# A change to a kernel

A Trainium2 kernel in raw Bass. Each change is traced through the code before it is run; then its result is given, and at the end why.

## The inputs

The reference program's inputs, by name, type and shape:

~~~text
x: float32 [64, 256, 256]
ctx_1024: float32 [64, 120, 256]
g_xattn: float32 [2]
g_ffn: float32 [2]
L0_xattn_Wq: float32 [1024, 256]
L0_xattn_Wk: float32 [1024, 256]
L0_xattn_Wv: float32 [1024, 256]
L0_xattn_Wo: float32 [256, 1024]
L0_xattn_bo: float32 [256]
L0_ffn_gate_w: float32 [256, 8]
L0_ffn_gate_b: float32 [8]
L0_ffn_expert_w: float32 [8, 256, 256]
L0_ffn_expert_b: float32 [8, 256]
L1_xattn_wq: float32 [256, 256]
L1_xattn_bq: float32 [256]
L1_xattn_wk: float32 [256, 256]
L1_xattn_bk: float32 [256]
L1_xattn_wv: float32 [256, 256]
L1_xattn_bv: float32 [256]
L1_xattn_wo: float32 [256, 256]
L1_xattn_bo: float32 [256]
L1_ffn_router_indices: int32 [512, 2]
L1_ffn_routing_weights: float32 [512, 8]
L1_ffn_gate_up_proj: float32 [8, 256, 512]
L1_ffn_gate_up_proj_bias: float32 [8, 512]
L1_ffn_down_proj: float32 [8, 256, 256]
L1_ffn_down_proj_bias: float32 [8, 256]
~~~

## The kernel

This version passes the check below. Parts that the changes do not touch are left out, as marked.

~~~python
from contextlib import ExitStack
import concourse.bass as bass
from concourse import mybir
F32 = mybir.dt.float32
F32R = mybir.dt.float32r
I32 = mybir.dt.int32
ALU = mybir.AluOpType
ACT = mybir.ActivationFunctionType
AX_X = mybir.AxisListType.X
P = 128
B, S, D = 64, 256, 256
NK = 120
T = S // P
KD = D // P
H = 16
DH0, DH1 = 64, 16
INNER = H * DH0
NPAIR = H // 2
QUADS = H // 4
HR1 = 32 // DH1
HPM = P // DH1
ROWS4 = 4
NE = 8
NTOK = 512
TT = NTOK // P
EPS = 1e-5
THRESHOLD = 0.1
SWIGLU_ALPHA, LIMIT = 1.702, 7.0
SCALE0, SCALE1 = DH0 ** -0.5, DH1 ** -0.5
ORDER = (
    ("x_st", 0), ("n_load", 0), ("z_hi", 1), ("n_stat", 0), ("y_ffn", 0), ("y_k", 0), ("y_ffn", 1), ("y_v", 0),
    ("z_out", 0), ("x_pv", 0), ("x_mul", 0), ("y_ffn", 2), ("x_pv", 1), ("n_norm", 0), ("y_ffn", 3), ("x_st", 1),
    ("x_pv", 2), ("x_mul", 1), ("x_hi", 0), ("x_mul", 2), ("x_hi", 1), ("y_ffn", 4), ("x_pv", 3), ("y_ffn", 5),
    ("x_mul", 3), ("x_hi", 2), ("x_pv", 4), ("x_mul", 4), ("x_hi", 3), ("x_hi", 4), ("y_ffn", 6), ("x_pv", 5),
    ("y_ffn", 7), ("y_stat3", 0), ("n_ctx", 0), ("n_tr", 0), ("y_norm3", 0), ("x_mul", 5), ("n_k", 0), ("x_pv", 6),
    ("y_tr3", 0), ("p_load", 0), ("x_hi", 5), ("n_k", 1), ("x_pv", 7), ("x_mul", 6), ("x_hi", 6), ("x_mul", 7),
    ("y_q", 0), ("x_hi", 7), ("n_v", 0), ("y_res", 0), ("x_out", 0), ("y_max", 0), ("x_out", 1), ("x_out", 2),
    ("y_max", 1), ("x_out", 3), ("n_res", 0), ("p_stat", 0), ("y_maxt", 0), ("n_q", 0), ("n_q", 1), ("y_maxt", 1),
    ("p_norm", 0), ("n_q", 2), ("n_max", 0), ("n_q", 3), ("p_tr2", 0), ("y_st", 0), ("n_max", 1), ("n_max", 2),
    ("p_gate", 0), ("n_max", 3), ("n_maxt", 0), ("p_lg", 0), ("y_st", 1), ("n_maxt", 1), ("y_pv", 0), ("p_wt", 0),
    ("y_mul", 0), ("y_pv", 1), ("n_v", 1), ("p_eb", 0), ("y_mul", 1), ("y_hi", 0), ("p_ctx", 0),
)
AHEAD = {"n": 1, "x": 0, "p": 0, "y": -1, "z": -2}
FILLS = ("n_ctx", "n_tr", "n_k", "n_v", "n_q", "n_max", "n_maxt", "p_tr2", "p_gate", "p_lg", "p_ctx", "p_wt", "p_eb",
         "x_pv", "z_out", "y_pv", "y_k", "y_v", "y_ffn", "y_tr3", "y_q", "y_max", "y_maxt")
NG = 4
def ring_jobs():
    jobs = []
    for name, k in ORDER:
        if name in FILLS:
            each = {"n_max": 2, "y_max": ROWS4}.get(name, 1)
            jobs += [(name, each * k + o) for o in range(each)]
    return jobs
JOBS = ring_jobs()
BANK = {job: at % NG for at, job in enumerate(JOBS)}
def fills(bank, j):
    return [job for job in JOBS if BANK[job] == bank and 0 <= j + AHEAD[job[0][0]] < B]
BEFORE = [{j: sum(len(fills(bank, u)) for u in range(-1, j)) for j in range(-1, B + 2)} for bank in range(NG)]
X_K, X_V, X_Q, X_MAX, X_MAXT = ([(name, c) for c in range(n)] for name, n in (
    ("n_k", 2), ("n_v", 2), ("n_q", 4), ("n_max", 8), ("n_maxt", 2)))
X_CTX, X_TR, Y_TR2, Y_GATE, Y_LG, Y_CTX, Y_WT, Y_EB, Y_K, Y_V, Y_TR3, Y_Q = ((name, 0) for name in (
    "n_ctx", "n_tr", "p_tr2", "p_gate", "p_lg", "p_ctx", "p_wt", "p_eb", "y_k", "y_v", "y_tr3", "y_q"))
X_PV, Y_PV, Y_OUT = [("x_pv", p) for p in range(NPAIR)], [("y_pv", m) for m in range(KD)], ("z_out", 0)
Y_FFN, Y_MAX, Y_MAXT = ([(name, j) for j in range(n)] for name, n in (("y_ffn", 8), ("y_max", 8), ("y_maxt", 2)))
def steps(x, y, n, p, z):
    batch = {"x": x, "y": y, "n": n, "p": p, "z": z}
    return [(name, k, batch[name[0]]) for name, k in ORDER if batch[name[0]] is not None]
class Signal:
    def __init__(self, sem, per):
        self.sem, self.per = sem, per
    def wait(self, eng, i, k):
        value = i * self.per + k
        if isinstance(value, int) and value <= 0:
            return
        eng.wait_ge(self.sem, value)
class Ring:
    def __init__(self, banks, filled, emptied):
        self.banks, self.filled, self.emptied = banks, filled, emptied
    def bank(self, job):
        return self.banks[BANK[job]]
    def count(self, i, job):
        bank, ahead = BANK[job], AHEAD[job[0][0]]
        j = i - ahead if isinstance(i, int) else 2
        mine = fills(bank, j)
        value = BEFORE[bank][j] + mine.index(job) + 1
        return value if isinstance(i, int) else i * len(mine) + (value - (2 + ahead) * len(mine))
    def reached(self, eng, sems, job, value):
        if not isinstance(value, int) or value > 0:
            eng.wait_ge(sems[BANK[job]], value)
    def to_fill(self, eng, i, job, *used):
        jobs = job if isinstance(job, list) else [job]
        for job in jobs:
            self.reached(eng, self.emptied, job, self.count(i, job) - 1)
        self.all_empty(eng, i, [u for u in used if BANK[u] not in [BANK[job] for job in jobs]])
    def full(self, eng, i, job):
        self.reached(eng, self.filled, job, self.count(i, job))
    def empty(self, eng, i, job):
        self.reached(eng, self.emptied, job, self.count(i, job))
    def all_empty(self, eng, i, jobs):
        for bank in range(NG):
            last = [job for job in jobs if BANK[job] == bank]
            if last:
                self.empty(eng, i, max(last, key=lambda job: (-AHEAD[job[0][0]], JOBS.index(job))))
    def has_filled(self, ins, job):
        ins.then_inc(self.filled[BANK[job]], 1)
    def has_emptied(self, ins, job):
        ins.then_inc(self.emptied[BANK[job]], 1)
def flamingo_stack(nc, x, ctx, gates, wq, wk, wv, wo, bo, gate_b, ew, eb, w1, w1k, w1v, bqkv1, bo1,
                   router_idx, router_w, gu, gu_b, dn, dn_b, out):
    es = ExitStack()
    with es:
        def sb(name, shape, dt=F32):
            return es.enter_context(nc.sbuf_tensor(name, shape, dt))
        def pb(name):
            return es.enter_context(nc.psum_tensor(name, [P, 512], F32))
        def sem(name):
            return es.enter_context(nc.semaphore(name))
        def signal(name, per=1):
            return Signal(sem(name), per)
        def pair(name, shape):
            return sb(name + "_hi", shape, F32R), sb(name + "_lo", shape, F32R)
# ... lines 122 to 125 left out
        wk_s, wv_s = sb("wk_s", [P, KD, INNER]), sb("wv_s", [P, KD, INNER])
        w1k_s, w1v_s = sb("w1k_s", [P, KD, D]), sb("w1v_s", [P, KD, D])
        eb3 = sb("eb3", [P, D], F32R)
        stage = (wk_s, wv_s)
        def w1q_s(n):
            return w1_s[n][:, 0:KD * D].rearrange("p (k n) -> p k n", k=KD)
        def w1o_s(n):
            return w1_s[n][:, KD * D:2 * KD * D].rearrange("p (k n) -> p k n", k=KD)
        gate_s = pair("gate", [P, KD, P])
        ident = sb("ident", [P, P])
        ident_r, ident_y = sb("ident_r", [P, NPAIR], F32R), sb("ident_y", [P, KD * HR1], F32R)
        own_head, own_row = sb("own_head", [P, HPM]), sb("own_row", [P, HR1])
        tg = sb("tg", [P, 4])
        bo_tg, bo1_tg = sb("bo_tg", [P, D]), sb("bo1_tg", [P, D])
        gate_b_s = sb("gate_b_s", [NE, 1])
        bqkv1_s = sb("bqkv1_s", [P, 3, KD])
        neg_half, eps = sb("neg_half", [P, TT]), sb("eps", [P, T])
        x_in = sb("x_in", [P, T, D])
        x_res = sb("x_res", [P, T, D])
        x_st6, x_mv, x_rstd = sb("x_st6", [P, T, 6]), sb("x_mv", [P, T, 2]), sb("x_rstd", [P, 2, T])
        xT = pair("xT", [P, KD, S])
        q = pair("q", [P, NPAIR, S])
        kT = pair("kT", [P, NPAIR, NK])
        kmx, half = sb("kmx", [P, NPAIR, 2, NK], F32R), sb("half", [P, 2])
        vx = sb("vx", [P, H, P])
        x_nm, x_nmT = sb("x_nm", [P, T, P]), sb("x_nmT", [P, S], F32R)
        xn = sb("xn", [P, T, D])
        ctx_in, ctxT = sb("ctx_in", [NK, D]), sb("ctxT", [P, KD, NK])
        prob = sb("prob", [NK, 2, 2, 2, S])
        an, inv = sb("an", [P, 3, S]), sb("inv", [64, 2, 2 * S])
        x1 = sb("x1", [P, T, D])
        y_st6, y_mv, y_rstd = sb("y_st6", [P, T, 6]), sb("y_mv", [P, T, 2]), sb("y_rstd", [P, 2, T])
        yT = pair("yT", [P, KD, S])
        lg_w, lg_n, lgT = sb("lg_w", [P, T, P]), sb("lg_n", [P, 4, T]), sb("lgT", [P, S])
        lg = lg_w[:, :, 0:NE]
        wT = sb("wT", [P, S], F32R)
        q1 = pair("q1", [P, KD, S])
        k1 = pair("k1", [P, KD, NK])
        kbd1 = pair("kbd1", [P, KD, HR1, NK])
        vx1 = sb("vx1", [P, H * P])
        turned, y_an, y_sums = sb("turned", [P, HR1, S // 32, 32]), sb("y_an", [P, S // 32, HR1, DH1]), sb("y_sums", [P, HR1, S // 32])
        y_nm, y_nmT = sb("y_nm", [P, T, P]), sb("y_nmT", [P, S], F32R)
        y_x3 = sb("y_x3", [P, T, D])
        eb_s = y_x3[:, 0, :]
        vx1_rows = vx1[:, 0:2 * H * DH1].rearrange("p (h c) -> p h c", c=2 * DH1)
        g_banks = [pb(f"g{n}") for n in range(NG)]
        xg, yg = g_banks[0:2], g_banks[2:4]
        scores = es.enter_context(nc.psum_tensor("scores", [P, ROWS4, 512], F32))
        pv = [scores[:, 2, :], scores[:, 3, :]]
        stage_in = [sem("stage_in0"), sem("stage_in1")]
        small_in = sem("small_in")
        last_in = sem("last_in")
        split_hi, split_lo = sem("split_hi"), sem("split_lo")
        gate_zeroed = sem("gate_zeroed")
        tanh_done, const_done, setup_done = sem("tanh_done"), sem("const_done"), sem("setup_done")
        ring = Ring(g_banks, [sem(f"filled{n}") for n in range(NG)], [sem(f"emptied{n}") for n in range(NG)])
        x_loaded, ctx_loaded, ctx1_loaded = (signal("x_loaded", 16), signal("ctx_loaded", 16),
                                             signal("ctx1_loaded", 16))
        x_stats, x_rs, x_resd, x_normed = (signal("x_stats", 2), signal("x_rs", 2), signal("x_resd"),
                                           signal("x_normed"))
        x_hi = signal("x_hi", 7)
        x_kmx = signal("x_kmx", 2)
        x_scored, x_probs = signal("x_scored", QUADS), signal("x_probs", QUADS)
        x_logged = signal("x_logged", NPAIR)
        x_recip = signal("x_recip", NPAIR)
        x_out_in, x_made = signal("x_out_in"), signal("x_made")
        x_attn_hi, x_attn_lo = signal("x_attn_hi", NPAIR), signal("x_attn_lo", NPAIR)
        y_stats, y_rs, y_resd, y_normed = (signal("y_stats", 4), signal("y_rs", 4), signal("y_resd"),
                                           signal("y_normed", 2))
        y_hi, y_kmask = signal("y_hi", 4), signal("y_kmask", 1)
        y_gated, y_exp, y_wt_hi = signal("y_gated", 9), signal("y_exp"), signal("y_wt_hi")
        y_acc = signal("y_acc", NE)
        y_scored, y_probs = signal("y_scored", KD), signal("y_probs", QUADS)
        y_turned, y_attn = signal("y_turned", 4), signal("y_attn", 2)
        y_attn_hi, y_attn_lo = signal("y_attn_hi", 2), signal("y_attn_lo", 2)
        y_stored = signal("y_stored", 16)
        m_in, m_zeroed, m_gu_in, m_dn_in = sem("m_in"), sem("m_zeroed"), [sem(f"m_gu_in{r}") for r in range(2)], [sem(f"m_dn_in{r}") for r in range(2)]
        (m_norm, m_rs, m_coef, m_tr, m_trc, m_up, m_gate, m_upc, m_sig, m_inter, m_down, m_acc, m_stored, m_glu) = (
# ... lines 204 to 206 left out
        out_rows = out.rearrange("b (t p) d -> b p t d", p=P)
        def flat(a):
            return a.rearrange("p k n -> p (k n)")
        wv_f, wk_f = flat(wv_s[:]), flat(wk_s[:])
# ... lines 211 to 219 left out
        M_COEF = 1 + 3 * TT
# ... lines 221 to 224 left out
        block = es.enter_context(nc.Block())
        def run(eng, table):
            def one(*batches):
                for name, k, i in steps(*batches):
                    if name in table:
                        table[name](i, k)
            one(None, None, 0, None, None)
            one(0, None, 1, 0, None)
            one(1, 0, 2, 1, None)
            one(2, 1, 3, 2, 0)
            with eng.Fori(3, B - 1) as i:
                one(i, i - 1, i + 1, i, i - 2)
            one(B - 1, B - 2, None, B - 1, B - 3)
            one(None, B - 1, None, None, B - 2)
            one(None, None, None, None, B - 1)
# ... lines 240 to 242 left out
        NSPLIT = len(splits)
        def staged(n):
            return flat(stage[n % 2][:])[:, 0:splits[n][0].shape[1]]
        EB_ROWS = (0, 32, 64)
        SMALL = 16 * 11
        ZEROED, CONST = 10, 13
        SET_UP = 6
        @block.sync
        def _(sp):
            for n in range(NSPLIT):
# ... lines 253 to 255 left out
                if n == 0:
# ... lines 257 to 261 left out
                    for r in EB_ROWS:
                        sp.dma_start(eb_s[r:r + NE, :], eb).then_inc(small_in, 16)
            sp.dma_start(w1k_s[:], w1k).then_inc(last_in, 16)
            sp.dma_start(w1v_s[:], w1v).then_inc(last_in, 16)
            sp.wait_ge(split_lo, NSPLIT)
            sp.dma_start(wk_s[:], wk).then_inc(last_in, 16)
            sp.dma_start(wv_s[:], wv).then_inc(last_in, 16)
            def y_out(i, _):
                ring.empty(sp, i, Y_OUT)
                sp.dma_start(out_rows[i], y_x3[:]).then_inc(y_stored.sem, 16)
# ... lines 272 to 289 left out
        def _(pool):
# ... lines 291 to 293 left out
            g.iota(expert_no[:], pattern=[[1, NE]], base=0, channel_multiplier=0,
                   allow_small_or_imprecise_dtypes=True).then_inc(const_done, 1)
            g.memset(vx[:], 1.0).then_inc(const_done, 1)
            pool.wait_ge(const_done, ZEROED)
            g.affine_select(out=ident[:], in_=ident[:], compare_op=ALU.not_equal, fill=1.0, base=0,
# ... lines 299 to 304 left out
            def rstd(mv, rs, stats, k_stats, done, k, i):
                stats.wait(pool, i, k_stats)
                g.tensor_tensor(rs[:, 0, :], mv[:, :, 1], eps[:], ALU.add).then_inc(done.sem, 1)
                done.wait(pool, i, k + 1)
                g.tensor_tensor(rs[:, 1, :], rs[:, 0, :], neg_half[:, 0:T], ALU.pow).then_inc(done.sem, 1)
            def n_norm(i, _):
                rstd(x_mv, x_rstd, x_stats, 2, x_rs, 0, i)
            def n_res(i, _):
                x_loaded.wait(pool, i, 16)
                x_made.wait(pool, i, 0)
                g.tensor_tensor(x_res[:], x_in[:], bo_tg[:].unsqueeze(1).broadcast_to([P, T, D]),
                                ALU.add).then_inc(x_resd.sem, 1)
            def y_norm2(i, _):
                rstd(y_mv, y_rstd, y_stats, 2, y_rs, 0, i)
            def y_stat3(i, _):
                rstd(y_mv, y_rstd, y_stats, 4, y_rs, 2, i)
            def y_res(i, _):
                y_stored.wait(pool, i, 0)
                g.tensor_tensor(y_x3[:], x1[:], bo1_tg[:].unsqueeze(1).broadcast_to([P, T, D]),
                                ALU.add).then_inc(y_resd.sem, 1)
            def y_k(i, _):
                ring.empty(pool, i, Y_K)
                for part in range(2):
                    last = g.tensor_tensor(
                        kbd1[part][:], k1[part][:].bitcast(F32).unsqueeze(2).broadcast_to([P, KD, HR1, NK]),
                        own_row[:].unsqueeze(1).unsqueeze(3).broadcast_to([P, KD, HR1, NK]), ALU.mult)
                last.then_inc(y_kmask.sem, 1)
            def x_k(i, c):
                x_hi.wait(pool, i, 2 + c)
                g.tensor_tensor(kmx[:, 4 * c:4 * c + 4, :, :],
                                kT[0][:, 4 * c:4 * c + 4, :].bitcast(F32).unsqueeze(2).broadcast_to([P, 4, 2, NK]),
                                half[:].unsqueeze(1).unsqueeze(3).broadcast_to([P, 4, 2, NK]),
                                ALU.mult).then_inc(x_kmx.sem, 1)
            def x_lo(i, p):
                x_attn_hi.wait(pool, i, p + 1)
                g.tensor_tensor(q[1][:, p, :], an[:, p % 3, :], q[0][:, p, :].bitcast(F32),
                                ALU.subtract).then_inc(x_attn_lo.sem, 1)
# ... lines 342 to 352 left out
        def _(act):
            a = nc.scalar
            for n in range(NSPLIT):
                act.wait_ge(stage_in[n % 2], 16 * (n // 2 + 1))
                a.copy(splits[n][1], staged(n)).then_inc(split_hi, 1)
            act.wait_ge(small_in, SMALL)
            a.activation(tg[:], tg[:], ACT.Tanh).then_inc(tanh_done, 1)
            a.preload_act_table_set('natural_log_exp_and_others')
            act.wait_ge(const_done, CONST)
            a.copy(eb3[:], eb_s)
            for j in range(ROWS4):
                rows = slice(32 * j, 32 * j + 32)
                a.copy(own_row[rows, :], own_head[rows, HR1 * j:HR1 * (j + 1)])
                a.copy(ident_y[rows, :], ident[rows, 32 * j:32 * j + KD * HR1])
            act.wait_ge(split_lo, NSPLIT)
            act.wait_ge(gate_zeroed, 2)
            for n in range(2):
                a.copy(gate_s[n][:, :, 0:NE],
                       w1_s[n][:, 2 * KD * D:].rearrange("p (k n) -> p k n", k=KD))
            a.copy(ident_r[0:64, :], ident[0:64, 0:NPAIR])
            a.copy(ident_r[64:128, :], ident[64:128, 64:64 + NPAIR]).then_inc(setup_done, 1)
            def hi_of(done, i, job, cols, dst):
                ring.full(act, i, job)
                a.copy(dst, ring.bank(job)[:, 0:cols]).then_inc(done.sem, 1)
            def x_tr(i, _):
                hi_of(x_hi, i, X_TR, KD * S, flat(xT[0][:]))
            def x_ctx(i, _):
                ring.full(act, i, X_CTX)
                ring.has_emptied(a.copy(flat(ctxT[:]), ring.bank(X_CTX)[:, 0:KD * NK]), X_CTX)
            def y_ctx(i, _):
                ring.full(act, i, Y_CTX)
                ring.has_emptied(a.copy(flat(ctxT[:]), ring.bank(Y_CTX)[:, 0:KD * NK]), Y_CTX)
            def n_load(i, _):
                x_resd.wait(act, i, 0)
                act.dma_start(x_in[:], x_rows[i]).then_inc(x_loaded.sem, 16)
                act.dma_start(ctx_in[:], ctx[i]).then_inc(ctx_loaded.sem, 16)
            def p_load(i, _):
                act.dma_start(ctx_in[:], ctx[i]).then_inc(ctx1_loaded.sem, 16)
            def x_k(i, c):
                hi_of(x_hi, i, X_K[c], 4 * NK, flat(kT[0][:, 4 * c:4 * c + 4, :]))
            def x_v(i, c):
                ring.full(act, i, X_V[c])
                ring.has_emptied(a.copy(vx[0:NK, 8 * c:8 * c + 8, 0:DH0],
                                      ring.bank(X_V[c])[0:NK, :].rearrange("p (h d) -> p h d", d=DH0)), X_V[c])
            def x_q(i, c):
                hi_of(x_hi, i, X_Q[c], 2 * S, flat(q[0][:, 2 * c:2 * c + 2, :]))
            def y_tr(job):
                return lambda i, _: hi_of(y_hi, i, job, KD * S, flat(yT[0][:]))
            def biased_hi(i, job, cols, dst, b):
                ring.full(act, i, job)
                for m in range(KD):
                    last = a.activation(dst[:, m, :], ring.bank(job)[:, m * cols:(m + 1) * cols], ACT.Identity,
                                        bias=bqkv1_s[:, b, m:m + 1])
                last.then_inc(y_hi.sem, 1)
            def y_k(i, _):
                y_kmask.wait(act, i, 0)
                biased_hi(i, Y_K, NK, k1[0], 1)
            def y_q(i, _):
                biased_hi(i, Y_Q, S, q1[0], 0)
            def y_v(i, _):
                ring.full(act, i, Y_V)
                ring.has_emptied(a.copy(vx1_rows[0:NK, :, 0:DH1],
                                        ring.bank(Y_V)[0:NK, 0:D].rearrange("p (h d) -> p h d", d=DH1)), Y_V)
            def y_gate(i, _):
                ring.full(act, i, Y_GATE)
                ring.has_emptied(a.activation(lgT[0:NE, :], ring.bank(Y_GATE)[0:NE, 0:S], ACT.Identity, bias=gate_b_s[:]),
                               Y_GATE)
            def y_lg(i, _):
                ring.empty(act, i, Y_LG)
                a.activation(lg, lg, ACT.Exp).then_inc(y_exp.sem, 1)
            def y_wt(i, _):
                ring.full(act, i, Y_WT)
                for r in (EB_ROWS[0], EB_ROWS[2]):
                    last = a.copy(wT[r:r + NE, :], ring.bank(Y_WT)[0:NE, 0:S])
                last.then_inc(y_wt_hi.sem, 1)
            def x_maxt_copy(i, t):
                ring.full(act, i, X_MAXT[t])
                ring.has_emptied(a.copy(x_nmT[:, t * P:(t + 1) * P], ring.bank(X_MAXT[t])[:, 0:P]), X_MAXT[t])
            def y_maxt_copy(i, t):
                ring.full(act, i, Y_MAXT[t])
                ring.has_emptied(a.copy(y_nmT[:, t * P:(t + 1) * P], ring.bank(Y_MAXT[t])[:, 0:P]), Y_MAXT[t])
            def exp(e, banks, scale, done):
                a.activation(prob[:, e % 2].rearrange("p o u s -> p (o u s)"),
                             scores[0:NK, banks, :].rearrange("p o c -> p (o c)"), ACT.Exp, scale=scale).then_inc(done.sem, 1)
            def x_st(i, g):
                for e in (2 * g, 2 * g + 1):
                    x_scored.wait(act, i, e + 1)
                    if e >= 2:
                        ring.full(act, i, X_PV[2 * e - 3])
                    exp(e, slice(e % 2 * 2, e % 2 * 2 + 2), SCALE0, x_probs)
            def y_st(i, m):
                y_scored.wait(act, i, m + 1)
                for e in (2 * m, 2 * m + 1):
                    if e == 2:
                        ring.full(act, i, Y_PV[0])
                    exp(e, slice(e % 2 * 2, e % 2 * 2 + 2), SCALE1, y_probs)
            def invert(sums, dst, logged, inverted, i, k):
                a.activation(dst, sums, ACT.Ln).then_inc(logged.sem, 1)
                logged.wait(act, i, k)
                a.activation(dst, dst, ACT.Exp, scale=-1.0).then_inc(inverted.sem, 1)
            def x_pv(i, p):
                ring.full(act, i, X_PV[p])
                if p >= 2:
                    ring.empty(act, i, X_PV[p - 2])
                invert(ring.bank(X_PV[p])[64:128, :], inv[:, p % 2, :], x_logged, x_recip, i, p + 1)
            def x_attn_split(i, p):
                ring.empty(act, i, X_PV[p])
                a.copy(q[0][:, p, :], an[:, p % 3, :]).then_inc(x_attn_hi.sem, 1)
            def y_attn_split(i, m):
                y_attn.wait(act, i, m + 1)
                a.activation(q1[0][:, m, :], an[:, m, :], ACT.Identity,
                             bias=bqkv1_s[:, 2, m:m + 1]).then_inc(y_attn_hi.sem, 1)
            run(act, {"n_load": n_load, "p_load": p_load, "n_tr": x_tr, "n_ctx": x_ctx, "n_k": x_k, "n_v": x_v,
                      "n_q": x_q, "p_tr2": y_tr(Y_TR2), "p_ctx": y_ctx, "y_k": y_k, "y_v": y_v, "p_gate": y_gate, "p_lg": y_lg,
                      "p_wt": y_wt, "y_tr3": y_tr(Y_TR3), "y_q": y_q, "n_maxt": x_maxt_copy, "y_maxt": y_maxt_copy,
                      "x_st": x_st, "y_st": y_st,
                      "x_pv": x_pv, "x_hi": x_attn_split, "y_hi": y_attn_split, "z_hi": y_attn_split})
            for k in range(KD):
                act.wait_ge(m_tr, k + 1)
                a.copy(xmT[:, k, :], pv[k]).then_inc(m_trc, 1)
            act.wait_ge(m_tr, KD + 1)
            act.wait_ge(m_rs, 3)
            a.copy(m_cT[0:NE, :], xg[0][0:NE, :]).then_inc(m_trc, 1)
            for n in range(KD * NE):
                act.wait_ge(m_gate, n + 1)
                if n >= 1:
                    act.wait_ge(m_inter, n)
                a.activation(m_s, m_g, ACT.Sigmoid, scale=SWIGLU_ALPHA).then_inc(m_sig, 1)
        @block.tensor
        def _(pe):
# ... lines 483 to 487 left out
            def products(out_, terms, first=True, last=True):
# ... lines 489 to 494 left out
                return ins
            def products32(out_, terms):
                for n, (lhsT, rhs) in enumerate(terms):
                    ins = t_.matmul(out_, lhsT, rhs, start=n == 0, stop=n == len(terms) - 1)
                return ins
            def both(parts, *at):
                return parts[0][at], parts[1][at]
            ALL = slice(None)
            def transposes(job, src, normed, k_normed):
                def step(i, _):
                    normed.wait(pe, i, k_normed)
                    ring.to_fill(pe, i, job)
                    for k in range(KD):
                        for t in range(T):
                            ins = t_.transpose(ring.bank(job)[:, k * S + t * P:k * S + (t + 1) * P],
                                               src[:, t, k * P:(k + 1) * P], ident[:])
                    ring.has_filled(ins, job)
                return step
            def ctx_transposes(job, src, loaded):
                def step(i, _):
                    loaded.wait(pe, i, 16)
                    ring.to_fill(pe, i, job)
                    for k in range(KD):
                        ins = t_.transpose(ring.bank(job)[:, k * NK:(k + 1) * NK], src[:, k * P:(k + 1) * P],
                                           ident[0:NK, 0:NK])
                    ring.has_filled(ins, job)
                return step
            def x_k(i, c):
                ring.to_fill(pe, i, X_K[c], X_CTX)
                for m in range(4):
                    col = (4 * c + m) * P
                    ins = products32(ring.bank(X_K[c])[:, m * NK:(m + 1) * NK],
                                     [(wk_s[:, k, col:col + P], ctxT[:, k, :]) for k in range(KD)])
                ring.has_filled(ins, X_K[c])
            def x_v(i, c):
                ring.to_fill(pe, i, X_V[c], X_CTX)
                ins = products32(ring.bank(X_V[c])[0:NK, :],
                                 [(ctxT[:, k, :], wv_s[:, k, 512 * c:512 * (c + 1)]) for k in range(KD)])
                ring.has_filled(ins, X_V[c])
            def x_q(i, c):
                ring.to_fill(pe, i, X_Q[c], X_TR)
                for m in range(2):
                    col = slice((2 * c + m) * P, (2 * c + m + 1) * P)
                    ins = products(ring.bank(X_Q[c])[:, m * S:(m + 1) * S],
                                   [(both(wq_s, ALL, k, col), both(xT, ALL, k, ALL)) for k in range(KD)])
                ring.has_filled(ins, X_Q[c])
            def x_max(i, n):
# ... lines 542 to 544 left out
                for job, pairs in zip(X_MAX[2 * n:2 * n + 2], ((0, 1), (2, 3))):
# ... lines 546 to 548 left out
                    ring.has_filled(ins, job)
            def y_max(i, t):
                jobs = Y_MAX[ROWS4 * t:ROWS4 * (t + 1)]
                y_kmask.wait(pe, i, 1)
# ... lines 553 to 560 left out
            def x_maxt_in_(i, t):
                ring.to_fill(pe, i, X_MAXT[t], *X_MAX[4 * t:4 * t + 4])
                ins = t_.transpose(ring.bank(X_MAXT[t])[:, 0:P], x_nm[:, t, :], ident[:])
                ring.has_filled(ins, X_MAXT[t])
            def y_maxt_in_(i, t):
                ring.to_fill(pe, i, Y_MAXT[t], *Y_MAX[ROWS4 * t:ROWS4 * (t + 1)])
                ins = t_.transpose(ring.bank(Y_MAXT[t])[:, 0:P], y_nm[:, t, :], ident[:])
                ring.has_filled(ins, Y_MAXT[t])
# ... lines 569 to 582 left out
            def x_st(i, g):
                ring.all_empty(pe, i, X_MAXT)
                for e in (2 * g, 2 * g + 1):
                    if g >= 1:
                        x_probs.wait(pe, i, e - 1)
                    scores_of_quad(e, lambda rows, p: both(kT, rows, p, ALL),
                                   lambda rows, p: both(q, rows, p, ALL), x_nmT).then_inc(x_scored.sem, 1)
            def y_st(i, m):
                ring.all_empty(pe, i, Y_MAXT)
                if m == 0:
                    x_made.wait(pe, min(i, B - 2) if isinstance(i, int) else i, 2)
                else:
                    y_probs.wait(pe, i, 2)
                for h in range(HR1):
                    cols = slice(h * S, (h + 1) * S)
                    for a, b in ((0, 0), (1, 0), (0, 1)):
                        for j in range(ROWS4):
                            rows = slice(32 * j, 32 * j + 32)
                            t_.matmul(scores[0:NK, j, cols], kbd1[a][rows, m, h, :], q1[b][rows, m, :],
                                      start=a + b == 0, stop=False)
                    for j in range(ROWS4):
                        rows, c = slice(32 * j, 32 * j + 32), HR1 * m + h
                        ins = t_.matmul(scores[0:NK, j, cols], ident_y[rows, c:c + 1].broadcast_to([32, NK]),
                                        y_nmT[rows, :], start=False, stop=True)
                ins.then_inc(y_scored.sem, 1)
            def x_pv(i, p):
                x_probs.wait(pe, i, p // 2 + 1)
                ring.to_fill(pe, i, X_PV[p], *(X_V if p == 0 else ()))
                for o in range(2):
                    ins = t_.matmul(ring.bank(X_PV[p])[:, o * S:(o + 1) * S], vx[0:NK, 2 * p + o, :], prob[:, p // 2 % 2, o, p % 2, :],
                                    start=True, stop=True)
                ring.has_filled(ins, X_PV[p])
            def y_pv(i, m):
                y_probs.wait(pe, i, 2 * m + 2)
                ring.to_fill(pe, i, Y_PV[m], Y_V)
                for h in range(HR1):
                    for j in range(ROWS4):
                        ins = t_.matmul(ring.bank(Y_PV[m])[32 * j:32 * j + 32, h * S:(h + 1) * S],
                                        vx1_rows[0:NK, HPM * m + HR1 * j + h, :], prob[:, j // 2, j % 2, h, :],
                                        start=True, stop=True)
                ring.has_filled(ins, Y_PV[m])
            def x_out(i, c):
                t, k0 = c // 2, (c % 2) * 4
                x_attn_lo.wait(pe, i, k0 + 4)
                ins = products(scores[:, 0, t * D:(t + 1) * D],
                               [(both(q, ALL, k, slice(t * P, (t + 1) * P)), both(wo_s, ALL, k, ALL))
                                for k in range(k0, k0 + 4)], first=k0 == 0, last=k0 == 4)
                if c == 3:
                    ins.then_inc(x_out_in.sem, 1)
            def y_k(i, _):
                ring.to_fill(pe, i, Y_K, Y_CTX)
                for m in range(KD):
                    ins = products32(ring.bank(Y_K)[:, m * NK:(m + 1) * NK],
                                     [(w1k_s[:, k, m * P:(m + 1) * P], ctxT[:, k, :]) for k in range(KD)])
                ring.has_filled(ins, Y_K)
            def y_v(i, _):
                ring.to_fill(pe, i, Y_V, Y_CTX)
                ins = products32(ring.bank(Y_V)[0:NK, 0:D], [(ctxT[:, k, :], w1v_s[:, k, :]) for k in range(KD)])
                ring.has_filled(ins, Y_V)
            def y_gate(i, _):
                ring.to_fill(pe, i, Y_GATE, Y_TR2)
                ring.has_filled(products(ring.bank(Y_GATE)[:, 0:S],
                                       [(both(gate_s, ALL, k, ALL), both(yT, ALL, k, ALL))
                                        for k in range(KD)]), Y_GATE)
            def y_lg(i, _):
                ring.to_fill(pe, i, Y_LG, Y_GATE)
                for t in range(T):
                    ins = t_.transpose(ring.bank(Y_LG)[:, t * P:(t + 1) * P], lgT[:, t * P:(t + 1) * P], ident[:])
                ring.has_filled(ins, Y_LG)
            def y_wt(i, _):
                y_gated.wait(pe, i, 9)
                ring.to_fill(pe, i, Y_WT)
                for t in range(T):
                    ins = t_.transpose(ring.bank(Y_WT)[:, t * P:(t + 1) * P], lg_w[:, t, :], ident[:])
                ring.has_filled(ins, Y_WT)
            def y_eb(i, _):
                ring.to_fill(pe, i, Y_EB, Y_WT)
                for t in range(T):
                    ins = t_.matmul(ring.bank(Y_EB)[:, t * D:(t + 1) * D], wT[:, t * P:(t + 1) * P], eb3[:],
                                    start=True, stop=True)
                ring.has_filled(ins, Y_EB)
            def y_ffn(i, j):
                t, n = j % T, j // T
                ring.to_fill(pe, i, Y_FFN[j], Y_TR2)
# ... lines 667 to 669 left out
                ring.has_filled(ins, Y_FFN[j])
            def y_q(i, _):
                ring.to_fill(pe, i, Y_Q, Y_TR3)
                for m in range(KD):
                    col = slice(m * P, (m + 1) * P)
                    ins = products(ring.bank(Y_Q)[:, m * S:(m + 1) * S],
                                   [((w1q_s(0)[:, k, col], w1q_s(1)[:, k, col]), both(yT, ALL, k, ALL))
                                    for k in range(KD)])
                ring.has_filled(ins, Y_Q)
            def y_out(i, _):
                y_attn_lo.wait(pe, i, 2)
                ring.to_fill(pe, i, Y_OUT)
                for t in range(T):
                    ins = products(ring.bank(Y_OUT)[:, t * D:(t + 1) * D],
                                   [(both(q1, ALL, k, slice(t * P, (t + 1) * P)),
                                     (w1o_s(0)[:, k, :], w1o_s(1)[:, k, :])) for k in range(KD)])
                ring.has_filled(ins, Y_OUT)
            run(pe, {
                "n_tr": transposes(X_TR, xn, x_normed, 1),
                "n_ctx": ctx_transposes(X_CTX, ctx_in, ctx_loaded),
                "p_ctx": ctx_transposes(Y_CTX, ctx_in, ctx1_loaded),
                "n_k": x_k, "n_v": x_v, "n_q": x_q, "p_tr2": transposes(Y_TR2, xn, y_normed, 1),
                "y_k": y_k, "y_v": y_v, "p_gate": y_gate, "p_lg": y_lg, "n_max": x_max, "p_wt": y_wt, "p_eb": y_eb,
                "y_ffn": y_ffn, "n_maxt": x_maxt_in_, "x_st": x_st, "y_st": y_st,
                "x_pv": x_pv, "y_pv": y_pv, "y_tr3": transposes(Y_TR3, xn, y_normed, 2), "y_q": y_q,
                "y_max": y_max, "y_maxt": y_maxt_in_, "x_out": x_out, "z_out": y_out})
            pe.wait_ge(m_norm, 3)
            for k in range(KD):
                for t in range(TT):
                    ins = t_.transpose(pv[k][:, t * P:(t + 1) * P], xmn[:, t, k * P:(k + 1) * P],
                                       ident[:])
                ins.then_inc(m_tr, 1)
            pe.wait_ge(m_coef, M_COEF)
            for t in range(TT):
                ins = t_.transpose(xg[0][0:NE, t * P:(t + 1) * P], coef[:, :, t], ident[:])
            ins.then_inc(m_tr, 1)
# ... lines 706 to 734 left out
        def _(dve):
# ... lines 736 to 764 left out
            def normalise(src, mv, rs, dst, normed):
                for t in range(T):
                    ins = v.tensor_scalar(dst[:, t, :], src[:, t, :], mv[:, t, 0:1], rs[:, 1, t:t + 1],
                                          ALU.subtract, ALU.mult)
                ins.then_inc(normed.sem, 1)
            def n_stat(i, _):
                x_loaded.wait(dve, i, 16)
                statistics(x_in, x_st6, x_mv, x_stats)
            def n_norm(i, _):
                x_rs.wait(dve, i, 2)
                normalise(x_in, x_mv, x_rstd, xn, x_normed)
            def p_stat(i, _):
                x_made.wait(dve, i, 1)
                statistics(x1, y_st6, y_mv, y_stats)
            def p_norm(i, _):
                y_rs.wait(dve, i, 2)
                normalise(x1, y_mv, y_rstd, xn, y_normed)
            def y_stat3(i, _):
                ring.all_empty(dve, i, Y_FFN[6:8])
                statistics(x1, y_st6, y_mv, y_stats)
            def y_norm3(i, _):
                y_rs.wait(dve, i, 4)
                normalise(x1, y_mv, y_rstd, xn, y_normed)
            def lo_of(done, k, i, job, cols, dst, hi):
                done.wait(dve, i, k)
                ring.has_emptied(v.tensor_tensor(dst, ring.bank(job)[:, 0:cols], hi.bitcast(F32), ALU.subtract), job)
            def x_tr(i, _):
                lo_of(x_hi, 1, i, X_TR, KD * S, flat(xT[1][:]), flat(xT[0][:]))
            def x_k(i, c):
                lo_of(x_hi, 2 + c, i, X_K[c], 4 * NK, flat(kT[1][:, 4 * c:4 * c + 4, :]), flat(kT[0][:, 4 * c:4 * c + 4, :]))
            def normalised(pvo, k, dst):
                for o in range(2):
                    cols = slice(o * S, (o + 1) * S)
                    ins = v.tensor_tensor(dst[64 * o:64 * o + 64, :], pvo[0:64, cols], inv[:, k, cols], ALU.mult)
                return ins
            def x_mul(i, p):
                x_recip.wait(dve, i, p + 1)
                if p >= 3:
                    x_attn_lo.wait(dve, i, p - 2)
                ring.has_emptied(normalised(ring.bank(X_PV[p]), p % 2, an[:, p % 3, :]), X_PV[p])
            def y_mul(i, m):
                ring.full(dve, i, Y_PV[m])
                ring.has_emptied(v.transpose(turned[:].rearrange("p h b c -> p (h b c)"), ring.bank(Y_PV[m])[:]), Y_PV[m])
# ... lines 808 to 813 left out
                v.transpose(an[:, m, :], y_an[:].rearrange("p b h d -> p (b h d)")).then_inc(y_attn.sem, 1)
            def x_q(i, c):
                lo_of(x_hi, 4 + c, i, X_Q[c], 2 * S, flat(q[1][:, 2 * c:2 * c + 2, :]),
                      flat(q[0][:, 2 * c:2 * c + 2, :]))
            def y_tr(job, k):
                return lambda i, _: lo_of(y_hi, k, i, job, KD * S, flat(yT[1][:]), flat(yT[0][:]))
            def biased_lo(i, k, job, cols, parts, b):
                y_hi.wait(dve, i, k)
                for m in range(KD):
                    ins = v.scalar_tensor_tensor(out=parts[1][:, m, :], in0=ring.bank(job)[:, m * cols:(m + 1) * cols],
                                                 scalar=bqkv1_s[:, b, m:m + 1], in1=parts[0][:, m, :].bitcast(F32),
                                                 op0=ALU.add, op1=ALU.subtract)
                ring.has_emptied(ins, job)
            def y_k(i, _):
                y_kmask.wait(dve, i, 0)
                biased_lo(i, 2, Y_K, NK, k1, 1)
            def y_q(i, _):
                biased_lo(i, 4, Y_Q, S, q1, 0)
            def maxima(job, heads):
                ring.full(dve, *job)
                ring.has_emptied(v.tensor_reduce(heads, ring.bank(job[1])[:, 0:4 * NK].rearrange("p (h n) -> p h n", h=4),
                                                 AX_X, ALU.max, negate=True), job[1])
            def x_max(i, n):
                t, c = n // 2, n % 2
                by_pair = x_nm[:, t, :].rearrange("p (o k) -> p k o", o=2)
                for j in range(2):
                    maxima((i, X_MAX[2 * n + j]), by_pair[:, 4 * c + 2 * j:4 * c + 2 * j + 2, :])
            def y_max(i, t):
                for j in range(ROWS4):
                    maxima((i, Y_MAX[ROWS4 * t + j]), y_nm[:, t, 32 * j:32 * j + KD * HR1])
            def over_experts(a):
                return a.unsqueeze(2).broadcast_to([P, T, NE])
            def y_gate(i, _):
                done = y_gated
                ring.full(dve, i, Y_LG)
                logits = ring.bank(Y_LG)[:, 0:T * P].rearrange("p (t e) -> p t e", t=T)[:, :, 0:NE]
                v.tensor_reduce(lg_n[:, 0, :], logits, AX_X, ALU.max, negate=True).then_inc(done.sem, 1)
                done.wait(dve, i, 1)
                ring.has_emptied(v.tensor_tensor(lg, logits, over_experts(lg_n[:, 0, :]), ALU.add), Y_LG)
                ring.empty(dve, i, Y_LG)
                y_exp.wait(dve, i, 1)
                v.tensor_reduce(lg_n[:, 1, :], lg, AX_X, ALU.add).then_inc(done.sem, 1)
                done.wait(dve, i, 2)
                v.reciprocal(lg_n[:, 2, :], lg_n[:, 1, :]).then_inc(done.sem, 1)
                done.wait(dve, i, 3)
                v.tensor_tensor(lg, lg, over_experts(lg_n[:, 2, :]), ALU.mult).then_inc(done.sem, 1)
                done.wait(dve, i, 4)
                v.scalar_tensor_tensor(out=lg, in0=lg, scalar=THRESHOLD, in1=lg,
                                       op0=ALU.is_ge, op1=ALU.mult).then_inc(done.sem, 1)
                done.wait(dve, i, 5)
                v.tensor_reduce(lg_n[:, 1, :], lg, AX_X, ALU.add).then_inc(done.sem, 1)
                done.wait(dve, i, 6)
                v.scalar_tensor_tensor(out=lg_n[:, 3, :], in0=lg_n[:, 1, :], scalar=0.0, in1=lg_n[:, 1, :],
                                       op0=ALU.is_equal, op1=ALU.add).then_inc(done.sem, 1)
                done.wait(dve, i, 7)
                v.reciprocal(lg_n[:, 2, :], lg_n[:, 3, :]).then_inc(done.sem, 1)
                done.wait(dve, i, 8)
                v.scalar_tensor_tensor(out=lg, in0=lg, scalar=tg[:, 2:3], in1=over_experts(lg_n[:, 2, :]),
                                       op0=ALU.mult, op1=ALU.mult).then_inc(done.sem, 1)
            def y_wt(i, _):
                y_wt_hi.wait(dve, i, 1)
                lo_rows = slice(EB_ROWS[1], EB_ROWS[1] + NE)
                ring.has_emptied(v.tensor_tensor(wT[lo_rows, :], ring.bank(Y_WT)[0:NE, 0:S], wT[0:NE, :].bitcast(F32),
                                               ALU.subtract), Y_WT)
            def y_eb(i, _):
                ring.full(dve, i, Y_EB)
                ring.has_emptied(v.tensor_tensor(flat(x1[:]), ring.bank(Y_EB)[:], flat(x1[:]), ALU.add), Y_EB)
            def y_ffn(i, j):
                t, n = j % T, j // T
                y_gated.wait(dve, i, 9)
# ... lines 884 to 893 left out
            def y_attn_split(i, m):
                y_attn_hi.wait(dve, i, m + 1)
                v.scalar_tensor_tensor(out=q1[1][:, m, :], in0=an[:, m, :], scalar=bqkv1_s[:, 2, m:m + 1],
                                       in1=q1[0][:, m, :].bitcast(F32), op0=ALU.add,
                                       op1=ALU.subtract).then_inc(y_attn_lo.sem, 1)
            def x_out(i, c):
                if c == 3:
                    x_resd.wait(dve, i, 1)
# ... lines 902 to 905 left out
            def y_out(i, _):
                y_resd.wait(dve, i, 1)
                ring.full(dve, i, Y_OUT)
                ring.has_emptied(v.scalar_tensor_tensor(out=flat(y_x3[:]), in0=ring.bank(Y_OUT)[:], scalar=tg[:, 1:2],
                                                        in1=flat(y_x3[:]), op0=ALU.mult, op1=ALU.add), Y_OUT)
# ... lines 911 to 941 left out
            def add_down(t, scalar):
                dst, src = xm[:, t, :], scores[:, t // 2, (t % 2) * D:(t % 2 + 1) * D]
                if scalar is None:
                    return v.tensor_tensor(dst, src, dst, ALU.add)
                return v.scalar_tensor_tensor(out=dst, in0=src, scalar=scalar, in1=dst, op0=ALU.mult, op1=ALU.add)
# ... lines 947 to 951 left out
            def add_expert(e):
                dve.wait_ge(m_down, e + 2)
                for t in range(TT):
                    ins = add_down(t, coef[:, e, t:t + 1])
                ins.then_inc(m_acc, 1)
                dve.wait_ge(m_acc, e + 2)
# ... lines 958 to 978 left out
def kernel(**inputs):
# ... lines 980 to 985 left out
    def rows(w):
        return _np.ascontiguousarray(w.reshape(-1, P, w.shape[-1]).transpose(1, 0, 2))
    def columns(b):
        return b.reshape(-1, P).T
# ... lines 990 to 1011 left out
    for name in order:
        v = _np.ascontiguousarray(arrays[name])
        maps[f"in_{name}"] = v
        args.append(nc.dram_tensor(f"in_{name}", v.shape, _mybir.dt.from_np(v.dtype), kind="ExternalInput").ap())
    args.append(nc.dram_tensor("out_0", (B, S, D), F32, kind="ExternalOutput").ap())
# ... lines 1017 to 1020 left out
~~~

## The check

Each version is built for the chip and then run in the instruction-level simulator with its race detector on. The run must end, and the outputs must be finite and agree with the reference within bounds. A version can fail by a data race, a semaphore race, a deadlock, NaN or inf, wrong values, a read of memory that it has not written, or a refusal by the build. The simulator fills memory that was never written with NaN and refuses most reads of bytes that still belong to an earlier tile.

## Change 1, to the kernel above

~~~diff
--- before.py
+++ after.py
@@ -32,16 +32,16 @@
     ("z_out", 0), ("x_pv", 0), ("x_mul", 0), ("y_ffn", 2), ("x_pv", 1), ("n_norm", 0), ("y_ffn", 3), ("x_st", 1),
     ("x_pv", 2), ("x_mul", 1), ("x_hi", 0), ("x_mul", 2), ("x_hi", 1), ("y_ffn", 4), ("x_pv", 3), ("y_ffn", 5),
     ("x_mul", 3), ("x_hi", 2), ("x_pv", 4), ("x_mul", 4), ("x_hi", 3), ("x_hi", 4), ("y_ffn", 6), ("x_pv", 5),
-    ("y_ffn", 7), ("y_stat3", 0), ("n_ctx", 0), ("n_tr", 0), ("y_norm3", 0), ("x_mul", 5), ("n_k", 0), ("x_pv", 6),
-    ("y_tr3", 0), ("p_load", 0), ("x_hi", 5), ("n_k", 1), ("x_pv", 7), ("x_mul", 6), ("x_hi", 6), ("x_mul", 7),
-    ("y_q", 0), ("x_hi", 7), ("n_v", 0), ("y_res", 0), ("x_out", 0), ("y_max", 0), ("x_out", 1), ("x_out", 2),
-    ("y_max", 1), ("x_out", 3), ("n_res", 0), ("p_stat", 0), ("y_maxt", 0), ("n_q", 0), ("n_q", 1), ("y_maxt", 1),
-    ("p_norm", 0), ("n_q", 2), ("n_max", 0), ("n_q", 3), ("p_tr2", 0), ("y_st", 0), ("n_max", 1), ("n_max", 2),
-    ("p_gate", 0), ("n_max", 3), ("n_maxt", 0), ("p_lg", 0), ("y_st", 1), ("n_maxt", 1), ("y_pv", 0), ("p_wt", 0),
-    ("y_mul", 0), ("y_pv", 1), ("n_v", 1), ("p_eb", 0), ("y_mul", 1), ("y_hi", 0), ("p_ctx", 0),
+    ("y_ffn", 7), ("y_stat3", 0), ("p_hold", 0), ("n_ctx", 0), ("n_tr", 0), ("y_norm3", 0), ("x_mul", 5), ("n_k", 0),
+    ("x_pv", 6), ("y_tr3", 0), ("x_hi", 5), ("n_k", 1), ("x_pv", 7), ("x_mul", 6), ("x_hi", 6), ("x_mul", 7),
+    ("y_q", 0), ("x_hi", 7), ("n_v", 0), ("n_vx", 0), ("y_res", 0), ("x_out", 0), ("y_max", 0), ("x_out", 1),
+    ("x_out", 2), ("y_max", 1), ("x_out", 3), ("n_res", 0), ("p_stat", 0), ("y_maxt", 0), ("n_q", 0), ("n_q", 1),
+    ("y_maxt", 1), ("p_norm", 0), ("n_q", 2), ("n_max", 0), ("n_q", 3), ("p_tr2", 0), ("y_st", 0), ("n_max", 1),
+    ("n_max", 2), ("p_gate", 0), ("n_max", 3), ("n_maxt", 0), ("p_lg", 0), ("y_st", 1), ("n_maxt", 1), ("y_pv", 0),
+    ("p_wt", 0), ("y_mul", 0), ("y_pv", 1), ("n_v", 1), ("n_vx", 1), ("p_eb", 0), ("y_mul", 1), ("y_hi", 0),
 )
 AHEAD = {"n": 1, "x": 0, "p": 0, "y": -1, "z": -2}
-FILLS = ("n_ctx", "n_tr", "n_k", "n_v", "n_q", "n_max", "n_maxt", "p_tr2", "p_gate", "p_lg", "p_ctx", "p_wt", "p_eb",
+FILLS = ("n_ctx", "n_tr", "n_k", "n_v", "n_q", "n_max", "n_maxt", "p_tr2", "p_gate", "p_lg", "p_wt", "p_eb",
          "x_pv", "z_out", "y_pv", "y_k", "y_v", "y_ffn", "y_tr3", "y_q", "y_max", "y_maxt")
 NG = 4
 def ring_jobs():
@@ -58,8 +58,8 @@
 BEFORE = [{j: sum(len(fills(bank, u)) for u in range(-1, j)) for j in range(-1, B + 2)} for bank in range(NG)]
 X_K, X_V, X_Q, X_MAX, X_MAXT = ([(name, c) for c in range(n)] for name, n in (
     ("n_k", 2), ("n_v", 2), ("n_q", 4), ("n_max", 8), ("n_maxt", 2)))
-X_CTX, X_TR, Y_TR2, Y_GATE, Y_LG, Y_CTX, Y_WT, Y_EB, Y_K, Y_V, Y_TR3, Y_Q = ((name, 0) for name in (
-    "n_ctx", "n_tr", "p_tr2", "p_gate", "p_lg", "p_ctx", "p_wt", "p_eb", "y_k", "y_v", "y_tr3", "y_q"))
+X_CTX, X_TR, Y_TR2, Y_GATE, Y_LG, Y_WT, Y_EB, Y_K, Y_V, Y_TR3, Y_Q = ((name, 0) for name in (
+    "n_ctx", "n_tr", "p_tr2", "p_gate", "p_lg", "p_wt", "p_eb", "y_k", "y_v", "y_tr3", "y_q"))
 X_PV, Y_PV, Y_OUT = [("x_pv", p) for p in range(NPAIR)], [("y_pv", m) for m in range(KD)], ("z_out", 0)
 Y_FFN, Y_MAX, Y_MAXT = ([(name, j) for j in range(n)] for name, n in (("y_ffn", 8), ("y_max", 8), ("y_maxt", 2)))
 def steps(x, y, n, p, z):
@@ -147,10 +147,11 @@
         q = pair("q", [P, NPAIR, S])
         kT = pair("kT", [P, NPAIR, NK])
         kmx, half = sb("kmx", [P, NPAIR, 2, NK], F32R), sb("half", [P, 2])
-        vx = sb("vx", [P, H, P])
+        vx, v_new = sb("vx", [P, H, P]), sb("v_new", [NK, 2, H // 2 * DH0])
         x_nm, x_nmT = sb("x_nm", [P, T, P]), sb("x_nmT", [P, S], F32R)
         xn = sb("xn", [P, T, D])
         ctx_in, ctxT = sb("ctx_in", [NK, D]), sb("ctxT", [P, KD, NK])
+        ctx_y = sb("ctx_y", [P, KD, NK])
         prob = sb("prob", [NK, 2, 2, 2, S])
         an, inv = sb("an", [P, 3, S]), sb("inv", [64, 2, 2 * S])
         x1 = sb("x1", [P, T, D])
@@ -179,8 +180,8 @@
         gate_zeroed = sem("gate_zeroed")
         tanh_done, const_done, setup_done = sem("tanh_done"), sem("const_done"), sem("setup_done")
         ring = Ring(g_banks, [sem(f"filled{n}") for n in range(NG)], [sem(f"emptied{n}") for n in range(NG)])
-        x_loaded, ctx_loaded, ctx1_loaded = (signal("x_loaded", 16), signal("ctx_loaded", 16),
-                                             signal("ctx1_loaded", 16))
+        x_loaded, ctx_loaded = signal("x_loaded", 16), signal("ctx_loaded", 16)
+        ctx_held, v_moved = signal("ctx_held", 16), signal("v_moved", 32)
         x_stats, x_rs, x_resd, x_normed = (signal("x_stats", 2), signal("x_rs", 2), signal("x_resd"),
                                            signal("x_normed"))
         x_hi = signal("x_hi", 7)
@@ -378,22 +379,25 @@
                 hi_of(x_hi, i, X_TR, KD * S, flat(xT[0][:]))
             def x_ctx(i, _):
                 ring.full(act, i, X_CTX)
+                ctx_held.wait(act, i, 0)
                 ring.has_emptied(a.copy(flat(ctxT[:]), ring.bank(X_CTX)[:, 0:KD * NK]), X_CTX)
-            def y_ctx(i, _):
-                ring.full(act, i, Y_CTX)
-                ring.has_emptied(a.copy(flat(ctxT[:]), ring.bank(Y_CTX)[:, 0:KD * NK]), Y_CTX)
             def n_load(i, _):
                 x_resd.wait(act, i, 0)
                 act.dma_start(x_in[:], x_rows[i]).then_inc(x_loaded.sem, 16)
                 act.dma_start(ctx_in[:], ctx[i]).then_inc(ctx_loaded.sem, 16)
-            def p_load(i, _):
-                act.dma_start(ctx_in[:], ctx[i]).then_inc(ctx1_loaded.sem, 16)
+            def hold(i, _):
+                ring.empty(act, i, X_CTX)
+                act.dma_start(ctx_y[:], ctxT[:]).then_inc(ctx_held.sem, 16)
+            def x_vx(i, c):
+                ring.empty(act, i, X_V[c])
+                act.dma_start(vx[0:NK, 8 * c:8 * c + 8, 0:DH0],
+                              v_new[:, c, :].rearrange("p (h d) -> p h d", d=DH0)).then_inc(v_moved.sem, 16)
             def x_k(i, c):
                 hi_of(x_hi, i, X_K[c], 4 * NK, flat(kT[0][:, 4 * c:4 * c + 4, :]))
             def x_v(i, c):
+                v_moved.wait(act, i - 1, 16 * (c + 1))
                 ring.full(act, i, X_V[c])
-                ring.has_emptied(a.copy(vx[0:NK, 8 * c:8 * c + 8, 0:DH0],
-                                      ring.bank(X_V[c])[0:NK, :].rearrange("p (h d) -> p h d", d=DH0)), X_V[c])
+                ring.has_emptied(a.copy(v_new[:, c, :], ring.bank(X_V[c])[0:NK, :]), X_V[c])
             def x_q(i, c):
                 hi_of(x_hi, i, X_Q[c], 2 * S, flat(q[0][:, 2 * c:2 * c + 2, :]))
             def y_tr(job):
@@ -462,8 +466,8 @@
                 y_attn.wait(act, i, m + 1)
                 a.activation(q1[0][:, m, :], an[:, m, :], ACT.Identity,
                              bias=bqkv1_s[:, 2, m:m + 1]).then_inc(y_attn_hi.sem, 1)
-            run(act, {"n_load": n_load, "p_load": p_load, "n_tr": x_tr, "n_ctx": x_ctx, "n_k": x_k, "n_v": x_v,
-                      "n_q": x_q, "p_tr2": y_tr(Y_TR2), "p_ctx": y_ctx, "y_k": y_k, "y_v": y_v, "p_gate": y_gate, "p_lg": y_lg,
+            run(act, {"n_load": n_load, "p_hold": hold, "n_vx": x_vx, "n_tr": x_tr, "n_ctx": x_ctx, "n_k": x_k, "n_v": x_v,
+                      "n_q": x_q, "p_tr2": y_tr(Y_TR2), "y_k": y_k, "y_v": y_v, "p_gate": y_gate, "p_lg": y_lg,
                       "p_wt": y_wt, "y_tr3": y_tr(Y_TR3), "y_q": y_q, "n_maxt": x_maxt_copy, "y_maxt": y_maxt_copy,
                       "x_st": x_st, "y_st": y_st,
                       "x_pv": x_pv, "x_hi": x_attn_split, "y_hi": y_attn_split, "z_hi": y_attn_split})
@@ -607,7 +611,9 @@
                 ins.then_inc(y_scored.sem, 1)
             def x_pv(i, p):
                 x_probs.wait(pe, i, p // 2 + 1)
-                ring.to_fill(pe, i, X_PV[p], *(X_V if p == 0 else ()))
+                ring.to_fill(pe, i, X_PV[p])
+                if p % 4 == 0:
+                    v_moved.wait(pe, i, 16 * (p // 4 + 1))
                 for o in range(2):
                     ins = t_.matmul(ring.bank(X_PV[p])[:, o * S:(o + 1) * S], vx[0:NK, 2 * p + o, :], prob[:, p // 2 % 2, o, p % 2, :],
                                     start=True, stop=True)
@@ -630,14 +636,16 @@
                 if c == 3:
                     ins.then_inc(x_out_in.sem, 1)
             def y_k(i, _):
-                ring.to_fill(pe, i, Y_K, Y_CTX)
+                ctx_held.wait(pe, i, 16)
+                ring.to_fill(pe, i, Y_K)
                 for m in range(KD):
                     ins = products32(ring.bank(Y_K)[:, m * NK:(m + 1) * NK],
-                                     [(w1k_s[:, k, m * P:(m + 1) * P], ctxT[:, k, :]) for k in range(KD)])
+                                     [(w1k_s[:, k, m * P:(m + 1) * P], ctx_y[:, k, :]) for k in range(KD)])
                 ring.has_filled(ins, Y_K)
             def y_v(i, _):
-                ring.to_fill(pe, i, Y_V, Y_CTX)
-                ins = products32(ring.bank(Y_V)[0:NK, 0:D], [(ctxT[:, k, :], w1v_s[:, k, :]) for k in range(KD)])
+                ctx_held.wait(pe, i, 16)
+                ring.to_fill(pe, i, Y_V)
+                ins = products32(ring.bank(Y_V)[0:NK, 0:D], [(ctx_y[:, k, :], w1v_s[:, k, :]) for k in range(KD)])
                 ring.has_filled(ins, Y_V)
             def y_gate(i, _):
                 ring.to_fill(pe, i, Y_GATE, Y_TR2)
@@ -687,7 +695,6 @@
             run(pe, {
                 "n_tr": transposes(X_TR, xn, x_normed, 1),
                 "n_ctx": ctx_transposes(X_CTX, ctx_in, ctx_loaded),
-                "p_ctx": ctx_transposes(Y_CTX, ctx_in, ctx1_loaded),
                 "n_k": x_k, "n_v": x_v, "n_q": x_q, "p_tr2": transposes(Y_TR2, xn, y_normed, 1),
                 "y_k": y_k, "y_v": y_v, "p_gate": y_gate, "p_lg": y_lg, "n_max": x_max, "p_wt": y_wt, "p_eb": y_eb,
                 "y_ffn": y_ffn, "n_maxt": x_maxt_in_, "x_st": x_st, "y_st": y_st,
~~~

### Trace

1. The hunks in order.
   - `ORDER`: `("p_load", 0)` and `("p_ctx", 0)` go. `("p_hold", 0)` is added before `n_ctx`. `("n_vx", 0)` and `("n_vx", 1)` each follow their `n_v`.
   - `FILLS`, `Y_CTX`: `p_ctx` is removed from the PSUM ring.
   - SBUF: `v_new` `[120, 2, 512]` (4096 bytes a partition) and `ctx_y` `[128, 2, 120]` (960 bytes) are added.
   - Semaphores: `ctx1_loaded` goes; `ctx_held` (16 per batch) and `v_moved` (32 per batch) come.
   - ACT: `x_ctx` gains a `ctx_held` wait; `y_ctx` and `p_load` go; `hold` and `x_vx` issue DMAs; `x_v` writes `v_new` after a `v_moved` wait. The table follows.
   - PE: `x_pv` waits on `v_moved` instead of `X_V`; `y_k` and `y_v` wait on `ctx_held` and read `ctx_y`; `p_ctx` leaves the table.

2. Does removing `p_ctx` shift the banks? `BANK = {job: at % NG ...}` follows the order of `JOBS`, and `p_ctx` was the last entry of `ORDER`. `n_vx` and `p_hold` are not in `FILLS`, and the remaining fills keep their relative order. Every remaining job keeps its bank; one bank only loses a fill per iteration, and `BEFORE` is computed from the same lists. In the loop, `count` gives `BEFORE[2] + index + 1 + (i - ahead - 2) * len`. The fills at j=2 are complete: x=2, y=1, n=3, p=2, z=0. Counts stay exact.

3. `hold(i)`: it waits for `ring.empty(act, i, X_CTX)`, then copies `ctxT` to `ctx_y`. For batch 0, `X_CTX` lies at j=-1, its count is its place in that bank, and ACT's `x_ctx(0)` supplies that increment on completion. In a middle trip p=i and n=i+1, so `hold(i)` comes before `x_ctx(i+1)`, with `ctxT` still holding batch i. `x_ctx(i+1)` waits for `16*(i+1)`, which needs the increments of holds 0 to i. This closes the overwrite of `ctxT` during the DMA.

4. Can `hold(i)` overwrite `ctx_y` while `y_k(i-1)` or `y_v(i-1)` reads it? Both occur earlier in the same iteration, and ACT's own `y_k` and `y_v` execute `ring.full` for `Y_K` and `Y_V` before `hold(i)` is issued. PE's filled increments sit on the last matmul, and the Trainium skill, on TensorE, says matmuls complete in program order. The reads are finished. PE's wait `ctx_held.wait(pe, i-1, 16)` is `16*i`, exactly the total of holds 0 to i-1. `hold(i)` cannot be in flight beside `hold(i-1)`, since it follows those fills. This semaphore has one DMA at a time.

5. Removed waits around `ctx_in` and `ctxT`: `ctx_in` now has a single load per batch. `n_load(i+1)` follows ACT's `x_ctx(i)`, which waited for the transposes that read `ctx_in`. `x_ctx(i+1)` overwrites `ctxT` only after `n_ctx(i+1)` filled its bank; PE places that behind `n_v(i)` chunk 1 of the previous iteration. `x_k` and `x_v` still name `X_CTX` in `to_fill`. No stale or early read appears.

6. Legality: both DMAs are SBUF to SBUF, F32 to F32, issued from ACT, with partitions in dim 0. `v_new[:, c, :]` viewed as `[120, 8, 64]` matches the `vx` slice `[120, 8, 64]`, with a contiguous last dim. The ACT copy into `v_new` is `[120, 512]` from PSUM `[0:NK, :]`, also 512 columns. Growth is 5056 bytes a partition; the weight allocations are left out, so the total cannot be formed and nothing is concluded from it.

7. `vx` overwrite: `x_vx(i+1, 0)` comes after `("x_hi", 7)` on ACT, after ACT's `ring.full` for all eight `X_PV` of batch i. PE has finished reading `vx` for that batch, so both writes are free of that conflict. The source is ready too: `ring.empty(act, i, X_V[c])` waits for ACT's own copy into `v_new`. The `memset` of `vx` precedes ACT's `act.wait_ge(const_done, CONST)`.

8. `v_moved` values. Batch 0, in the first `one(None, None, 0, None, None)`: `x_v(0,0)` has value -16, no wait; `x_vx(0,0)` issues a DMA with +16; `x_v(0,1)` has value -32+32=0, no wait; `x_vx(0,1)` issues another with +16. In the next call, `x_pv(0,0)` on PE waits for 0*32+16=16, then `x_pv(0,4)` for 32.

9. Is the first DMA certain to be the one that satisfies 16? ACT, between `x_vx(0,0)` and `x_vx(0,1)`, would have to wait for the first DMA. The steps between for batch 0 are `n_q`, `n_maxt` and `n_v` 1. Their waits are on ring semaphores driven by PE; the only `v_moved` wait is in `x_v(0,1)`, with value 0, and it is skipped. No other batch is active in that call, so `x_pv`, the only other waiter, does not run there. The second DMA's `ring.empty(act, 0, X_V[1])` depends on the second projection, not on the first DMA. So the two can be in flight together as far as the code orders them.

10. Would the common ACT queue order their completions? The Trainium skill, on DMA queues, says completion is not FIFO per issuing engine, and warns that two DMAs in flight sharing one semaphore let a wait pass on the later one's increments; it asks for one semaphore per in-flight slot. The 120-partition copy uses 15 engines, and the sequencer posts the missing 1 at once, so partial counts of both DMAs mix. At value 16, `v_moved` can hold 1 to 15 from each. `x_pv(0,0)` reads `vx[0:NK, 0:2, :]`, which only the first DMA writes. The suspicion holds.

11. Middle trip, i=10: `x_pv(10,0)` waits for 336. DMAs (10,0) and (10,1) were issued in iteration 9. `x_v(10,1)` waited for 9*32+32=320, which covers batch 9 only. The pair again shares the step from 320 to 352. `x_v(11,0)` waits for the same 336 before rewriting `v_new[:, 0, :]`, though by that place ACT's `ring.full` on `X_PV[4]` follows PE's wait for 352, which covers both. The waits for a whole batch (`32*(i+1)`) are sound; the half-batch wait in `x_pv(i,0)` is not.

12. Other failures: all waits that the diff adds refer to earlier-issued work. The last batch's `n_vx` runs in the final loop trip, and `x_pv(63,4)` waits for 64*32=2048, which is reached. No deadlock appears. Unprinted parts of `x_max`, `y_max`, `x_out` and the expert phase are not changed by the diff.

13. Weighing: the ring, `ctx_y` and `ctxT` close. The defect is `v_moved.wait(pe, i, 16 * (p // 4 + 1))` at p=0, which either of two unordered DMA completions can help meet, from batch 0 on. In timing the first DMA probably lands long before, so values would be right; the detector is likely to object to the shared semaphore, and the resulting unordered read of `vx` is secondary. A semaphore race is forecast, the remaining doubt being whether the detector treats the same-queue DMAs as ordered.

Verdict before the run: it fails with a semaphore race (chance of passing: 27 in 100).

### Result

The version failed with a semaphore race.

~~~text
SemaphoreRace: PE (I-1495) waits for semaphore $121 v_moved >= 16, which can be met by Activation (I-473) (incremented it to 16) and also by Activation (I-489) (incremented it to 32): on hardware the wait may pass after either.
~~~

## Trying a fix

Steps 9 and 10 found it: PE's `v_moved >= 16` is `x_pv(0, 0)`; Activation I-473 and I-489 are the `x_vx` DMAs of halves 0 and 1, reaching 16 and 32. Each half needs its own count, for step 11's `x_v` waits too.

~~~diff
--- before.py
+++ after.py
@@ -182,5 +182,5 @@
         ring = Ring(g_banks, [sem(f"filled{n}") for n in range(NG)], [sem(f"emptied{n}") for n in range(NG)])
         x_loaded, ctx_loaded = signal("x_loaded", 16), signal("ctx_loaded", 16)
-        ctx_held, v_moved = signal("ctx_held", 16), signal("v_moved", 32)
+        ctx_held, v_moved = signal("ctx_held", 16), [signal(f"v_moved{c}", 16) for c in range(2)]
         x_stats, x_rs, x_resd, x_normed = (signal("x_stats", 2), signal("x_rs", 2), signal("x_resd"),
                                            signal("x_normed"))
@@ -392,9 +392,9 @@
                 ring.empty(act, i, X_V[c])
                 act.dma_start(vx[0:NK, 8 * c:8 * c + 8, 0:DH0],
-                              v_new[:, c, :].rearrange("p (h d) -> p h d", d=DH0)).then_inc(v_moved.sem, 16)
+                              v_new[:, c, :].rearrange("p (h d) -> p h d", d=DH0)).then_inc(v_moved[c].sem, 16)
             def x_k(i, c):
                 hi_of(x_hi, i, X_K[c], 4 * NK, flat(kT[0][:, 4 * c:4 * c + 4, :]))
             def x_v(i, c):
-                v_moved.wait(act, i - 1, 16 * (c + 1))
+                v_moved[c].wait(act, i, 0)
                 ring.full(act, i, X_V[c])
                 ring.has_emptied(a.copy(v_new[:, c, :], ring.bank(X_V[c])[0:NK, :]), X_V[c])
@@ -614,5 +614,5 @@
                 ring.to_fill(pe, i, X_PV[p])
                 if p % 4 == 0:
-                    v_moved.wait(pe, i, 16 * (p // 4 + 1))
+                    v_moved[p // 4].wait(pe, i, 16)
                 for o in range(2):
                     ins = t_.matmul(ring.bank(X_PV[p])[:, o * S:(o + 1) * S], vx[0:NK, 2 * p + o, :], prob[:, p // 2 % 2, o, p % 2, :],
~~~

Each half now counts 16 per batch. Before `x_vx(i + 1, c)` is issued, ACT's `x_v(i + 1, c)` waits for `16 * (i + 1)` on that half, so no later DMA can help meet PE's wait for batch i, and `v_new` is free again. The printed `ctx_held` waits already have this shape. One more semaphore is needed, and its total is not printed. A fault hidden behind the first message remains possible, but none shows in the printed lines. Chance of passing: 84 in 100.

The patched version passed the check.

The pass confirms that one signal per half, 16 a batch, ends the semaphore race, and the check finds no second fault behind it; the patched version was not run on a chip. It cures the fault: each wait now counts only its own half's DMAs. It gives up one further semaphore and nothing of the change. The printed `ctx_held` waits need no mending. The edit to `x_v`'s wait was not tested alone. That each half "needs" its own count says too much: on the one semaphore, a wait for the whole batch would also do, `32 * (i + 1)` in `x_pv(i, 0)` and `32 * i` in `x_v(i, 0)`, but it would hold the first pairs for half 1 as well. That version was not run.

## Why change 1 failed

The deciding rule is in the Trainium skill's DMA page: completion is not FIFO per issuing engine, so two DMAs in flight on one semaphore can meet a wait before the first has landed. Before the change, `x_pv` at p = 0 named `X_V` in `to_fill` and so waited for both ACT copies into `vx`.

A chip could be harmed: `x_pv` might read part of `vx` before its data lands. Not run.

The trace in hindsight. The forecast was right. Steps 9 and 10 decided it: no `v_moved` wait separates the two batch 0 DMAs, and the wait for 16 accepts either. The recounted values hold: -16, 0, 16, 32, then 336, 320 to 352, and 2048.

Step 10's "the sequencer posts the missing 1 at once" follows from k = 15 for 120 partitions: with both DMAs issued each has posted at least 1, so a count of 16 is 1 to 15 from each.

Step 13's doubt, whether the detector orders DMAs of one queue, is settled by the message. The patched version shows that the space left open in step 6 fits and that `ctx_held` needs no repair under this check.

To carry over. When a per-batch signal becomes the completion count of several DMAs, check each wait on it that earlier waits do not already cover: every increment that the wait does not count must be ordered after the wait, or after the increments that it counts. Where two DMAs can be in flight together, a wait for the first alone breaks this; give each its own semaphore, order the second after the first or after the wait, or wait for the total.
